# A change to a kernel

A Trainium2 kernel in raw Bass. Each change is traced through the code before it is run; then its result is given, and at the end why.

## The kernel

This version passes the check below. Parts that the changes do not touch are left out, as marked.

~~~python
from contextlib import ExitStack
import concourse.bass as bass
from concourse import mybir
F32 = mybir.dt.float32
BF16 = mybir.dt.bfloat16
I32 = mybir.dt.int32
U32 = mybir.dt.uint32
ALU = mybir.AluOpType
ACT = mybir.ActivationFunctionType
AX_X = mybir.AxisListType.X
P = 128
ALPHA = 0.2
NEG_INF = -9e15
EPS = 1e-5
def graph_attention_and_routed_experts(nc, x, adj, W, a_1, a_2, a_12, W_1, W_2, gate_w, gate_b, w1, b1, w2, b2,
                                       gamma, beta, out):
    G, N, D = x.shape
    TPG = N // P
    TILES = G * TPG
    TOK = G * N
    E, _, F = w1.shape
    FC = F // P
    K = 2
    assert D == P and N == 512 and FC == 2 and E == 16
    META = 1
    ROW = D + META
    TU = 16
    XS = 28
    YS = 16
    CH = 16
    BT = 4
    WS = 12
    NB = 8
    GROUPS = ((0, 10), (10, G))
    FULL = [(g1 - g0) * N * K // P for g0, g1 in GROUPS]
    REAL = [f + E - 1 for f in FULL]
    NT = sum(REAL)
    PLACES = [f + E for f in FULL]
    XT = sum(PLACES)
    SQ = 32
    XC = [-(-p // SQ) for p in PLACES]
    assert XT % TU == 0 and PLACES[0] % TU == 0
    TURNS = XT // TU
    BATCHES = -(-NT // BT)
    PER = 8
    SG = 3
    SD = 23
    YB = 6
    AB = 2
    VB = 4
    RB = 4
    PARTS = 3
    LAST_PARTS = ((0, 2), (2, 4))
    BURST = 4
    bins = [nc.dram_tensor(f"expert_bins_{u}", (sum(PLACES[:u + 1]) * P, ROW), F32, kind="Internal").ap()
            for u in range(2)]
    results = nc.dram_tensor("expert_results", (XT * P, D), F32, kind="Internal").ap()
    bias_parts = nc.dram_tensor("bias_parts", (PARTS, E, D), BF16, kind="Internal").ap()
    with ExitStack() as ctx:
        def sb(name, shape, dt=F32):
            return ctx.enter_context(nc.sbuf_tensor(name, shape, dt))
        def sem(name):
            return ctx.enter_context(nc.semaphore(name))
        bank = [ctx.enter_context(nc.psum_tensor(f"bank{i}", [P, 512], F32)) for i in range(8)]
        ident = sb("ident", [P, P])
        ident_bf = sb("ident_bf", [P, P], BF16)
        ones_bf = sb("ones_bf", [P, P], BF16)
        before_bf = sb("before_bf", [P, P], BF16)
        expert_no = sb("expert_no", [P, E])
        tile_row = sb("tile_row", [P, XT // SQ + 2])
        ones = sb("ones", [P, P])
        half = sb("half", [P, 2 * TPG])
        W_sb = sb("W_sb", [P, D])
        a12_sb = sb("a12_sb", [P, D])
        a1_sb = sb("a1_sb", [P, 1])
        a2_sb = sb("a2_sb", [P, 1])
        WT = sb("WT", [P, D])
        a12T = sb("a12T", [P, D])
        C_sb = sb("C_sb", [P, D])
        M_sb = sb("M_sb", [P, D])
        u1 = sb("u1", [P, 1])
        u2 = sb("u2", [P, 1])
        M_rows = sb("M_rows", [P, 2])
        W21 = sb("W21", [P, 2 * D])
        gate_sb = sb("gate_sb", [P, E])
        gate_bias = sb("gate_bias", [P, E])
        w2_sb = sb("w2_sb", [P, E * FC * D])
        b1_rows = sb("b1_rows", [E * FC, P])
        b1_cols = sb("b1_cols", [P, E * FC])
        b2_rows = sb("b2_rows", [E, D])
        b2_rest = sb("b2_rest", [E, 2, D])
        b2_part = sb("b2_part", [E, PARTS, D], BF16)
        b2_sum = sb("b2_sum", [PARTS * 32, E * D], BF16)
        gamma_all = sb("gamma_all", [P, D])
        beta_all = sb("beta_all", [P, D])
        x_sb = sb("x_sb", [P, TILES, D])
        row_min = sb("row_min", [P, TPG])
        row_sum = sb("row_sum", [P, TILES])
        gap = sb("gap", [P, TPG])
        gate_tanh = sb("gate_tanh", [P, TPG])
        with ExitStack() as graph_only:
            adj_sb = graph_only.enter_context(nc.sbuf_tensor("adj_sb", [P, TPG, N], I32))
            no_edge = graph_only.enter_context(nc.sbuf_tensor("no_edge", [P, TPG, N], BF16))
            relu4 = graph_only.enter_context(nc.sbuf_tensor("relu4", [P, 2, N], F32))
            prob = graph_only.enter_context(nc.sbuf_tensor("prob", [P, TPG, N], F32))
            vh = graph_only.enter_context(nc.sbuf_tensor("vh", [P, 2, TPG, 2 * D], F32))
            z = graph_only.enter_context(nc.sbuf_tensor("z", [P, TPG, D], F32))
            z_exp = graph_only.enter_context(nc.sbuf_tensor("z_exp", [P, TPG, D], F32))
        y = sb("y", [P, YS, D])
        yy = sb("yy", [P, YB, TPG, K * D])
        acc = sb("acc", [P, AB, TPG * D])
        feat = sb("feat", [P, TPG, D])
        featT = sb("featT", [P, 2, N])
        qT = sb("qT", [P, 2, N])
        probT = sb("probT", [P, TPG, N])
        rinv = sb("rinv", [P, TPG])
        bn = sb("bn", [P, 2 * TPG, 6])
        mv = sb("mv", [P, 2 * TPG, 2])
        var_eps = sb("var_eps", [P, 2 * TPG])
        rstd = sb("rstd", [P, 2 * TPG])
        feat_shift = sb("feat_shift", [P, TPG])
        row_out = sb("row_out", [P, RB, K, TPG, ROW])
        slots = sb("slots", [P, G, TPG, K], U32)
        x2T = sb("x2T", [P, N])
        logit = sb("logit", [P, TPG, E])
        top = sb("top", [P, TPG, 8])
        top_no = sb("top_no", [P, TPG, 8], U32)
        onehot = sb("onehot", [P, TPG * K, E])
        member = sb("member", [P, TPG, E], BF16)
        over = sb("over", [P, G + 1, E])
        tail_end = sb("tail_end", [P, G + 1, E])
        seg_end = sb("seg_end", [P, G, E])
        zeros = sb("zeros", [P, E])
        over_new = sb("over_new", [P, E])
        grown_up = sb("grown_up", [P, E], I32)
        grown = sb("grown", [P, E], I32)
        past_old = sb("past_old", [P, E])
        jump = sb("jump", [P, E])
        new_end = sb("new_end", [P, E])
        from_new = sb("from_new", [P, TPG, E])
        place = sb("place", [P, TPG, E])
        jumped = sb("jumped", [P, TPG, E])
        picked = sb("picked", [P, TPG * K, E])
        passed = [sb(f"passed{u}", [SQ, XC[u], (GROUPS[u][1] - GROUPS[u][0]) * E]) for u in range(2)]
        segment = [sb(f"segment{u}", [SQ, XC[u], SQ]) for u in range(2)]
        segment_row = [sb(f"segment_row{u}", [SQ, XC[u] * SQ]) for u in range(2)]
        segment_i = sb("segment_i", [1, XT], I32)
        expert_i = sb("expert_i", [1, XT], I32)
        xg = sb("xg", [P, XS, ROW])
        xgT = sb("xgT", [P, NB, P])
        w1_cur = sb("w1_cur", [P, WS, F])
        w1_all = sb("w1_all", [P, E, F])
        hidT = sb("hidT", [P, NB, F])
        final_mv = sb("final_mv", [P, VB, TPG, 2])
        final_var = sb("final_var", [P, VB, TPG])
        final_rstd = sb("final_rstd", [P, VB, TPG])
        final_root = sb("final_root", [P, VB, TPG])
        final_half = sb("final_half", [P, VB, TPG])
        s_early, s_gnn_w, s_late, s_const = sem("early_made"), sem("gnn_weights_loaded"), sem("late_loaded"), sem("constants_made")
        s_first_w, s_gate_w = sem("first_weights_loaded"), sem("gate_weights_loaded")
        s_M, s_u1, s_W21 = sem("query_weights_made"), sem("query_bias_steps"), sem("product_weights_centred")
        s_b1, s_b1_cols = sem("b1_transposed"), sem("b1_cols_copied")
        s_wt, s_wt_sb = sem("setup_matmul_done"), sem("setup_copied")
        s_x, s_adj = [sem(f"x_loaded_{u}") for u in range(3)], sem("adj_loaded")
        s_mask = sem("mask_made")
        s_bn, s_bn1, s_bn2 = sem("first_stats_made"), sem("feat_stats_made"), sem("row_stats_made")
        s_mv1, s_mv2 = sem("feat_variances_made"), sem("row_variances_made")
        s_rs1, s_rs2 = sem("feat_rstd_made"), sem("row_rstd_made")
        s_row_out, s_row_kept, s_slots = sem("row_out_copied"), sem("row_kept"), sem("slot_steps")
        s_pow = [sem("feat_rstd_step"), sem("row_rstd_step")]
        s_feat, s_x2n = sem("feat_made"), sem("rows_made")
        s_ft, s_ft_sb = sem("featT_done"), sem("featT_copied")
        s_qt, s_qt_sb = sem("qT_done"), sem("qT_copied")
        s_logit, s_fshift = sem("logits_done"), sem("feat_shift_made")
        s_hv, s_hv_sb = sem("vh_done"), sem("vh_copied")
        s_s, s_relu, s_em, s_exp = sem("scores_done"), sem("relu_made"), sem("masked_logits_made"), sem("prob_made")
        s_pt, s_pte, s_pto = sem("probT_done"), sem("probT_even_copied"), sem("probT_odd_copied")
        s_pv, s_z, s_e = sem("pv_done"), sem("z_made"), sem("elu_exp_made")
        s_zs, s_rinv = sem("z_steps"), sem("row_sums_inverted")
        s_x2t, s_x2t_sb = sem("x2T_done"), sem("x2T_copied")
        s_gate = sem("gate_steps")
        s_member, s_rank, s_slot = sem("member_made"), sem("rank_done"), sem("slots_made")
        s_bin = [sem(f"rows_in_bins_{r}") for r in range(RB)]
        s_tab, s_tab_done = sem("table_steps"), sem("table_made")
        s_blank, s_blank_bins = sem("blank_rows_made"), [[sem(f"bins_blanked_{u}_{c}") for c in range(PLACES[u] // CH)] for u in range(2)]
        s_blank_results = sem("unused_place_blanked")
        s_xg = [sem(f"tokens_loaded_{u}") for u in range(XS // BT)]
        s_tx, s_xgt = sem("xgT_done"), sem("xgT_copied")
        s_mm1, s_hr = sem("hidden_done"), sem("hidden_relu_made")
        s_w1 = sem("expert_w1_copied")
        s_mm2, s_y = sem("expert_out_done"), sem("expert_out_made")
        s_st = [sem(f"results_stored_{u}") for u in range(SG)]
        s_place = sem("places_made")
        s_gap, s_gtanh = sem("gap_made"), sem("gate_tanh_made")
        s_yy = [sem(f"results_loaded_{u}") for u in range(YB)]
        s_fvar = sem("final_var_made")
        s_sum, s_fs, s_beta = sem("tokens_summed"), sem("final_stats"), sem("beta_added")
        s_centred, s_fmv, s_frs, s_fo = sem("final_centred"), sem("final_mean_var"), sem("final_rstd"), sem("final_made")
        s_root, s_newton = sem("final_root_made"), sem("final_rstd_steps")
        s_out = sem("out_stored")
        s_b2, s_cut, s_parts = sem("b2_loaded"), sem("b2_cut_steps"), sem("b2_parts_stored")
        s_cleared, s_b2_sum = sem("b2_sum_cleared"), sem("b2_parts_loaded")
        s_yy_late, s_half_out = sem("late_results_loaded"), sem("last_half_made")
        s_settled = {name: sem(f"waited_{name}") for name in ("Pool", "DVE")}
        def wait_for(eng, s, value):
            if not isinstance(value, int) or value > 0:
                eng.wait_ge(s, value)
        def settle(eng):
            eng.sem_inc(s_settled[eng.engine.name], 1)
        def tiles_of(array, k):
            return array[:, k * TPG:(k + 1) * TPG] if isinstance(k, int) else array[:, bass.ds(k * TPG, TPG)]
        def xg_of(k):
            return x_sb[:, k * TPG:(k + 1) * TPG, :] if isinstance(k, int) else x_sb[:, bass.ds(k * TPG, TPG), :]
        def tile_at(array, k, i):
            t = k * TPG + i
            return array[:, bass.ds(t, 1)] if not isinstance(t, int) else array[:, t:t + 1]
        class Steps:
            def __init__(self, eng, s, turn, each, done=0):
                self.eng, self.s, self.turn, self.each, self.n = eng, s, turn, each, done
            def did(self, ins):
                ins.then_inc(self.s, 1)
                self.n += 1
            def wait(self):
                self.eng.wait_ge(self.s, self.turn * self.each + self.n)
            def end(self):
                assert self.n == self.each, (self.n, self.each)
        def turns(body, after=3):
            for k in range(-2, G + after):
                body(k, k % 2, k // 2)
        def has(k, back):
            return not isinstance(k, int) or 0 <= k - back < G
        named = [0]
        def int_registers(eng, table, at, n, high):
            named[0] += 1
            regs = [eng.alloc_register(f"{table.name}_{named[0]}_{i}") for i in range(n)]
            eng.reg_load(regs, table[0:1, bass.ds(at, n)] if not isinstance(at, int) else table[0:1, at:at + n])
            out = [nc.s_assert_within(eng.snap(r), 0, high, skip_runtime_bounds_check_because="made from counts")
                   for r in regs]
            return out, regs
        class TileNumbers:
            def __init__(self, eng, table, high):
                self.eng, self.table, self.high = eng, table, high
                self.held = {}
            def fetch(self, k):
                if k >= TURNS or k in self.held:
                    return
                old = self.held.pop(k - 2, None)
                if old is not None:
                    for r in old[1]:
                        self.eng.free_register(r)
                self.held[k] = int_registers(self.eng, self.table, k * TU, TU, self.high)
            def of(self, t):
                self.fetch(t // TU)
                return self.held[t // TU][0][t % TU]
            def ahead(self, t):
                if t % TU == TU // 2:
                    self.fetch(t // TU + 1)
        LAG = 3
        def pos(t):
            return t if t < REAL[0] else t - REAL[0] + PLACES[0]
        STATS = {g: 46 + 10 * g for g in range(G - 2)}
        CENTRE = {g: n + 1 for g, n in STATS.items()}
        FINAL = {g: n + 5 for g, n in STATS.items()}
        ROOT = {g: n + 7 for g, n in STATS.items()}
        STORE = {g: n + 28 for g, n in STATS.items()}
        def graph_at(t, where):
            found = [g for g, n in where.items() if n == t]
            return found[0] if found else None
        def begun(where, end):
            return sum(n < end for n in where.values())
        def group_of(t):
            u = 0 if t < REAL[0] else 1
            return (t - REAL[0] * u + 1) // PER + u * (REAL[0] // PER + 1)
        def last_tile(g):
            u = 0 if g < GROUPS[0][1] else 1
            return min(8 * (g - GROUPS[u][0] + 1) + E - 1, REAL[u]) - 1 + REAL[0] * u
        def tiles_for_gather(g, n):
            paced = last_tile(0) + 1 + (g * TPG * K + n) // BURST * (BURST + 1)
            return min(max(last_tile(g) + 1, paced), NT)
        def last_group(g):
            return group_of(last_tile(g))
        def chunks_used(u, g):
            def upto(n):
                return -(-min(8 * n + E - 1, REAL[u]) // CH) if n else 0
            n = g - GROUPS[u][0]
            return range(upto(n), upto(n + 1))
        TOKEN_BANKS, HIDDEN_BANKS, OUT_BANKS = (4, 5), (0, 1, 2, 3), (6, 7)
        ONE_OUT = 5
        def batch(b):
            return range(BT * b, min(BT * b + BT, NT))
        def loads(b):
            u = REAL[0]
            parts = (range(BT * b, min(BT * b + BT, u)), range(max(BT * b, u), batch(b)[-1] + 1))
            return [r for r in parts if len(r)]
        def loaded(eng, b):
            ring = XS // BT
            eng.wait_ge(s_xg[b % ring], 16 * sum(len(loads(c)) for c in range(b % ring, b + 1, ring)))
        def y_slot(t):
            return (pos(t) + 1) % YS
        def slot_user(t):
            return max((o for o in range(t) if pos(o) <= pos(t) - YS), default=-1)
        def stored_as(t):
            f = 0 if t < REAL[0] else REAL[0]
            return range(t, min(t + 2, f + REAL[f > 0])) if (t - f) % 2 else range(f, f + 1) if t == f else None
        def stored(eng, q):
            done = [t for t in range(NT) if stored_as(t) and group_of(t) <= q and group_of(t) % SG == q % SG]
            eng.wait_ge(s_st[q % SG], 16 * len(done))
        def pairs(b):
            return range(2 * b, 2 * b + len(batch(b)) // 2)
        def tokens_bank(b):
            return TOKEN_BANKS[b % 2]
        def hidden_bank(p):
            return HIDDEN_BANKS[p % 4]
        def out_bank(b):
            return OUT_BANKS[0] if b < ONE_OUT else OUT_BANKS[(b - ONE_OUT + 1) % 2]
        def out_user(b):
            return b - 1 if b < ONE_OUT else -1 if b == ONE_OUT else b - 2
        def xT_of(t):
            return bank[tokens_bank(t // BT)][:, t % BT * P:(t % BT + 1) * P]
        def hidden_of(t, c):
            o = t % 2 * F + c * P
            return bank[hidden_bank(t // 2)][:, o:o + P]
        def out_psum(t):
            return bank[out_bank(t // BT)][:, t % BT * D:(t % BT + 1) * D]
        def sums_of(g):
            return acc[:, g % AB, :]
        LATE = 5
        SPLIT_AT = 9
        CUTS = 5
        GATE_STEPS, SLOT_STEPS = 3, 6
        def bin_wait(eng, g):
            if g >= 0:
                eng.wait_ge(s_bin[g % RB], 16 * K * TPG * (g // RB + 1))
        block = ctx.enter_context(nc.Block())
        @block.sync
        def _(sp):
            x_v = x.rearrange("g (i p) d -> g p i d", p=P)
            adj_v = adj.rearrange("g (i p) j -> g p i j", p=P)
            def bcast(v, n):
                return v.rearrange("(a n) -> a n", a=1).to_broadcast((P, n))
            def load_x(g):
                sp.dma_start(xg_of(g), x_v[g]).then_inc(s_x[g % 3], 16)
            def load_adj(g):
                wait_for(sp, s_mask, g)
                sp.dma_start(adj_sb[:, :, :], adj_v[g]).then_inc(s_adj, 16)
            def blank(u, c):
                at = (c * CH + (PLACES[0] if u else 0)) * P
                sp.dma_start(bins[u][at:at + CH * P, :].rearrange("(p t) r -> p t r", p=P),
                             xg[:, 0:CH, :]).then_inc(s_blank_bins[u][c], 16)
            load_x(0)
            sp.dma_start(a2_sb[:, :], a_2).then_inc(s_first_w, 16)
# ... lines 352 to 389 left out
            def store(g):
                sp.wait_ge(s_fo, g + 1)
                sp.dma_start(out_v[g], xg_of(g)).then_inc(s_out, 16)
            def load_tokens(b):
                for r in loads(b):
                    u = 0 if r[0] < REAL[0] else 1
                    if r[0] in (0, REAL[0]):
                        for g in range(GROUPS[u][1] - RB, GROUPS[u][1]):
                            bin_wait(sp, g)
                    wait_for(sp, s_y, r[-1] - XS + 1)
                    v = r[0] % XS
                    sp.dma_start(xg[:, v:v + len(r), :],
                                 bins[u][pos(r[0]) * P:(pos(r[-1]) + 1) * P, :].rearrange("(t p) r -> p t r", p=P)).then_inc(
                        s_xg[r[0] // BT % (XS // BT)], 16)
            def store_results(t):
                r = stored_as(t)
                if r:
                    sp.wait_ge(s_y, r[-1] + 1)
                    v = y_slot(t)
                    sp.dma_start(results[pos(t) * P:(pos(r[-1]) + 1) * P, :].rearrange("(t p) d -> p t d", p=P),
                                 y[:, v:v + len(r), :]).then_inc(s_st[group_of(t) % SG], 16)
            for n in range(NT + SD):
                if n < NT and n % BT == 0:
                    load_tokens(n // BT)
                if n >= SD:
                    store_results(n - SD)
                if graph_at(n, STORE) is not None:
                    store(graph_at(n, STORE))
            for g in range(begun(STORE, NT + SD), G - 1):
                store(g)
            for c, (i0, i1) in enumerate(LAST_PARTS):
                sp.wait_ge(s_half_out, c + 1)
                sp.dma_start(out_v[G - 1][:, i0:i1, :], xg_of(G - 1)[:, i0:i1, :]).then_inc(s_out, 16)
            sp.wait_ge(s_out, 16 * (G + 1))
        @block.gpsimd
        def _(pool):
            nc.gpsimd.memset(ident[:, :], 0.0)
            nc.gpsimd.memset(before_bf[:, :], 1.0)
            nc.gpsimd.memset(ones_bf[:, :], 1.0)
            nc.gpsimd.memset(ones[:, :], 1.0)
            nc.gpsimd.memset(half[:, :], -0.5).then_inc(s_early, 1)
            pool.wait_ge(s_early, 1)
            nc.gpsimd.affine_select(ident[:, :], ident[:, :], [[-1, P]], ALU.not_equal, 1.0, base=0,
                                    channel_multiplier=1)
            nc.gpsimd.affine_select(before_bf[:, :], before_bf[:, :], [[1, P]], ALU.is_gt, 0.0, base=0,
                                    channel_multiplier=-1).then_inc(s_early, 1)
            pool.wait_ge(s_early, 2)
            nc.gpsimd.tensor_copy(ident_bf[:, :], ident[:, :])
            nc.gpsimd.iota(expert_no[:, :], [[1, E]], base=0, channel_multiplier=0,
                           allow_small_or_imprecise_dtypes=True)
            for u in range(2):
                at = XC[0] * u
                last = nc.gpsimd.iota(tile_row[:, at:at + XC[u]], [[P * SQ, XC[u]]], base=u * PLACES[0] * P,
                                      channel_multiplier=P, allow_small_or_imprecise_dtypes=True)
            last.then_inc(s_const, 1)
            def rstds(o, n, made, done):
                pool.wait_ge(made, n)
                settle(pool)
                nc.gpsimd.tensor_scalar(var_eps[:, o:o + TPG], mv[:, o:o + TPG, 1:2].rearrange("p a b -> p (a b)"), EPS,
                                        None, ALU.add).then_inc(s_pow[o // TPG], 1)
                pool.wait_ge(s_pow[o // TPG], n)
                if o == 0:
                    wait_for(pool, s_feat, n - 1)
                nc.gpsimd.tensor_tensor(rstd[:, o:o + TPG], var_eps[:, o:o + TPG], half[:, o:o + TPG],
                                        ALU.pow).then_inc(done, 1)
            def scatter_row(g, i, j):
                r = g % RB
                u = 0 if g < GROUPS[0][1] else 1
                if i == 0 and j == 0:
                    for c in chunks_used(u, g):
                        pool.wait_ge(s_blank_bins[u][c], 16)
                nc.gpsimd.indirect_dma_start(bins[u], bass.IndirectOffsetOnAxis(ap=slots[:, g, i, j:j + 1], axis=0),
                                             row_out[:, r, j, i, :], None).then_inc(s_bin[r], 16)
            def after_masked(k, i):
                if has(k, 0):
                    pool.wait_ge(s_em, k * TPG + i + 1)
            def after_prob(k, n):
                if has(k, 0):
                    pool.wait_ge(s_exp, k * TPG + n)
            def body(k, b, h):
                if k == 1:
                    nc.gpsimd.memset(b2_sum[:, :], 0.0).then_inc(s_cleared, 1)
                if k == G + 1:
                    rstds(TPG, k - 1, s_mv2, s_rs2)
                if has(k, 4):
                    pool.wait_ge(s_slot, k - 3)
                    pool.wait_ge(s_row_out, k - 3)
                    settle(pool)
                    scatter_row(k - 4, 0, 0)
                    after_masked(k, 0)
                    scatter_row(k - 4, 0, 1)
                    after_prob(k, 1)
                    scatter_row(k - 4, 1, 0)
                    after_masked(k, 1)
                    scatter_row(k - 4, 1, 1)
                if has(k, -2):
                    rstds(0, k + 3, s_mv1, s_rs1)
                if has(k, 4):
                    scatter_row(k - 4, 2, 0)
                if has(k, 2) and k <= G:
                    rstds(TPG, k - 1, s_mv2, s_rs2)
                if has(k, 4):
                    after_masked(k, 2)
                    scatter_row(k - 4, 2, 1)
                    after_masked(k, 3)
                    scatter_row(k - 4, 3, 0)
                    after_prob(k, 3)
                    scatter_row(k - 4, 3, 1)
            turns(body, 4)
            def gather_results(g):
                b, q = g % YB, last_group(g)
                for old in range(last_group(g - 1) + 1 if g else 0, q + 1):
                    stored(pool, old)
                wait_for(pool, s_sum, g - YB + 1)
                rows = (pos(max(t for t in range(NT) if group_of(t) == q)) + 1) * P
                for i in range(TPG):
                    for j in range(K):
                        pool.wait_ge(s_y, tiles_for_gather(g, i * K + j))
                        done = s_yy_late if g == G - 1 and i >= LAST_PARTS[1][0] else s_yy[b]
                        nc.gpsimd.indirect_dma_start(yy[:, b, i, j * D:(j + 1) * D], None, results[0:rows, :],
                                                     bass.IndirectOffsetOnAxis(ap=slots[:, g, i, j:j + 1],
                                                                               axis=0)).then_inc(done, 16)
            pool.wait_ge(s_blank_results, 16)
            for g in range(G):
                gather_results(g)
        @block.scalar
        def _(act):
            act.dma_start(W_sb[:, :], W).then_inc(s_first_w, 16)
            act.dma_start(a12_sb[:, :], a_12).then_inc(s_first_w, 16)
            act.preload_act_table(ACT.Exp)
            act.dma_start(W21[:, 0:D], W_2).then_inc(s_gnn_w, 16)
            act.dma_start(W21[:, D:2 * D], W_1).then_inc(s_gnn_w, 16)
            def copied(ins):
                ins.then_inc(s_wt_sb, 1)
            act.wait_ge(s_wt, 1)
            copied(nc.scalar.copy(WT[:, :], bank[0][:, 0:P]))
            copied(nc.scalar.copy(a12T[:, :], bank[0][:, P:2 * P]))
            act.wait_ge(s_wt, 2)
            copied(nc.scalar.copy(C_sb[:, :], bank[1][:, 0:D]))
            copied(nc.scalar.copy(u1[:, :], bank[1][:, D:D + 1]))
            copied(nc.scalar.copy(u2[:, :], bank[1][:, D + 1:D + 2]))
            def pt_copy(g, i):
                n = g * TPG + i
                act.wait_ge(s_pt, n + 1)
                wait_for(act, s_pv, n + 1 - TPG)
                nc.scalar.copy(probT[:, i, :], bank[2 + i % 2][:, :]).then_inc(s_pto if i % 2 else s_pte, 1)
            def relu(k, i):
                act.wait_ge(s_s, k * TPG + i + 1)
                nc.scalar.activation(relu4[:, i % 2, :], bank[i % 2][:, :], ACT.Relu, scale=4.0).then_inc(s_relu, 1)
            def exps(k, i):
                act.wait_ge(s_em, k * TPG + i + 1)
                nc.scalar.activation(prob[:, i, :], prob[:, i, :], ACT.Exp, bias=row_min[:, i:i + 1], scale=-1.0,
                                     accum_out=tile_at(row_sum, k, i)).then_inc(s_exp, 1)
            def elu_exp(g):
                act.wait_ge(s_z, g + 1)
                nc.scalar.activation(z_exp[:, :, :], z[:, :, :], ACT.Exp).then_inc(s_e, 1)
            def rows_copy(g):
                act.wait_ge(s_x2t, g + 1)
                nc.scalar.copy(x2T[:, :], bank[7][:, :]).then_inc(s_x2t_sb, 1)
            def products_copy(k, b):
                for pair in range(2):
                    act.wait_ge(s_hv, 2 * k + pair + 1)
                    if pair == 0:
                        wait_for(act, s_z, k - 1)
                    nc.scalar.copy(vh[:, b, 2 * pair:2 * pair + 2, :].rearrange("p a b -> p (a b)"),
                                   bank[4 + pair][:, :]).then_inc(s_hv_sb, 1)
            def features_copy(g, b):
                act.wait_ge(s_ft, g + 1)
                nc.scalar.activation(featT[:, b, :], bank[4][:, :], ACT.Identity, bias=ones[:, 0:1]).then_inc(s_ft_sb, 1)
            def queries_copy(g, b):
                act.wait_ge(s_qt, g + 1)
                if g == 0:
                    act.wait_ge(s_u1, 2)
                nc.scalar.activation(qT[:, b, :], bank[5][:, :], ACT.Identity, bias=u1[:, :]).then_inc(s_qt_sb, 1)
            def rows_out(g):
                act.wait_ge(s_x2n, g + 1)
                nc.scalar.copy(row_out[:, g % RB, 1, :, 0:D], row_out[:, g % RB, 0, :, 0:D]).then_inc(s_row_out, 1)
            def features(g):
                act.wait_ge(s_fshift, g + 1)
                wait_for(act, s_ft, g)
                for c in range(TPG):
                    last = nc.scalar.activation(feat[:, c, :], x_sb[:, g * TPG + c, :], ACT.Identity,
                                                bias=feat_shift[:, c:c + 1], scale=rstd[:, c:c + 1])
                last.then_inc(s_feat, 1)
            def gate_weights(g):
                act.wait_ge(s_gap, g + 1)
                nc.scalar.activation(gate_tanh[:, :], gap[:, :], ACT.Tanh, scale=-0.5).then_inc(s_gtanh, 1)
                act.wait_ge(s_gtanh, g + 1)
                for j in range(K):
                    nc.scalar.activation(row_out[:, g % RB, j, :, D:D + 1].rearrange("p a b -> p (a b)"), gate_tanh[:, :],
                                         ACT.Identity, bias=ones[:, 0:1], scale=1.0 - 2.0 * j)
            def body(k, b, h):
                if has(k, 0):
                    relu(k, 0)
                if has(k, 1):
                    pt_copy(k - 1, 0)
                if has(k, 0):
                    relu(k, 1)
                    exps(k, 0)
                if has(k, 3):
                    rows_copy(k - 3)
                if has(k, 1):
                    pt_copy(k - 1, 1)
                if has(k, 0):
                    products_copy(k, b)
                if has(k, 1):
                    pt_copy(k - 1, 2)
                    pt_copy(k - 1, 3)
                if has(k, 2):
                    elu_exp(k - 2)
                if has(k, 0):
                    exps(k, 1)
                    relu(k, 2)
                if has(k, -1):
                    features_copy(k + 1, 1 - b)
                if has(k, 3):
                    gate_weights(k - 3)
                    rows_out(k - 3)
                if has(k, 0):
                    relu(k, 3)
                if has(k, 0):
                    exps(k, 3)
                if has(k, -1):
                    queries_copy(k + 1, 1 - b)
                if has(k, 0):
                    exps(k, 2)
                if has(k, -2):
                    features(k + 2)
            turns(body, 0)
            experts = TileNumbers(act, expert_i, E - 1)
            def tokens_copy(b):
                act.wait_ge(s_tx, b + 1)
                wait_for(act, s_mm1, 2 * b - 2)
                n, o = len(batch(b)), BT * b % NB
                nc.scalar.copy(xgT[:, o:o + n, :].rearrange("p a d -> p (a d)"),
                               bank[tokens_bank(b)][:, 0:n * P]).then_inc(s_xgt, 1)
# ... lines 626 to 636 left out
            def final_root_of(g):
                act.wait_ge(s_fvar, g + 1)
                nc.scalar.activation(final_root[:, g % VB, :], final_var[:, g % VB, :], ACT.Sqrt).then_inc(s_root, 1)
# ... lines 640 to 656 left out
            for b in range(1, BATCHES):
# ... lines 658 to 672 left out
                for t in batch(b):
                    if graph_at(t, ROOT) is not None:
                        final_root_of(graph_at(t, ROOT))
            for g in range(begun(ROOT, NT), G - 1):
                final_root_of(g)
            for c, (i0, i1) in enumerate(LAST_PARTS):
# ... lines 679 to 682 left out
        def _(pe):
            mm = nc.tensor.matmul
            def keep_warm(n):
                for _ in range(n):
                    mm(bank[7][:, 0:P], ident[:, :], ident[:, :], start=True, stop=True)
# ... lines 688 to 702 left out
            def prob_transposes(g, i):
                pe.wait_ge(s_exp, g * TPG + i + 1)
                wait_for(pe, s_pto if i % 2 else s_pte, g * 2 + i // 2)
                for c in range(TPG):
                    last = nc.tensor.transpose(bank[2 + i % 2][:, c * P:(c + 1) * P], prob[:, i, c * P:(c + 1) * P],
                                               ident[:, :])
                last.then_inc(s_pt, 1)
            def scores(k, b, i):
                if i == 0:
                    pe.wait_ge(s_mask, k + 1)
                    pe.wait_ge(s_qt_sb, k + 1)
                wait_for(pe, s_em, k * TPG + i - 1)
                mm(bank[i % 2][:, :], ident_bf[:, :], no_edge[:, i, :], start=True, stop=False)
                mm(bank[i % 2][:, :], qT[:, b, i * P:(i + 1) * P], featT[:, b, :], start=False, stop=True).then_inc(s_s, 1)
# ... lines 717 to 725 left out
            def ranks(g):
                pe.wait_ge(s_member, g + 1)
                for a in range(TPG + 1):
                    o = bank[7][:, E * (a + 1):E * (a + 2)]
                    for c in range(a):
                        last = mm(o, ones_bf[:, :], member[:, c, :], start=(c == 0), stop=(a == TPG and c == a - 1))
                    if a < TPG:
                        last = mm(o, before_bf[:, :], member[:, a, :], start=(a == 0), stop=True)
                last.then_inc(s_rank, 1)
            def features_products(k, b):
                pe.wait_ge(s_ft_sb, k + 1)
# ... lines 737 to 744 left out
            def rows_transposes(g):
                pe.wait_ge(s_x2n, g + 1)
                wait_for(pe, s_slot, g)
                for c in range(TPG):
                    last = nc.tensor.transpose(bank[7][:, c * P:(c + 1) * P], row_out[:, g % RB, 0, c, 0:D], ident[:, :])
                last.then_inc(s_x2t, 1)
            def logits(g):
                pe.wait_ge(s_x2t_sb, g + 1)
                if g == 0:
                    pe.wait_ge(s_gate_w, 16 * 2)
                for c in range(TPG):
                    last = mm(bank[7][:, E * (c + 1):E * (c + 2)], x2T[:, c * P:(c + 1) * P], gate_sb[:, :],
                              start=True, stop=True)
                last.then_inc(s_logit, 1)
            def features_transposes(g):
                pe.wait_ge(s_feat, g + 1)
                wait_for(pe, s_hv_sb, 2 * g - 1)
                for i in range(TPG):
                    last = nc.tensor.transpose(bank[4][:, i * P:(i + 1) * P], feat[:, i, :], ident[:, :])
                last.then_inc(s_ft, 1)
            def queries(g, b):
                pe.wait_ge(s_ft_sb, g + 1)
                wait_for(pe, s_hv_sb, 2 * g)
                mm(bank[5][:, :], M_sb[:, :], featT[:, b, :], start=True, stop=True).then_inc(s_qt, 1)
            def query_sums():
                pe.wait_ge(s_M, 3)
                mm(bank[0][:, 0:1], M_sb[:, :], ones[:, 0:1], start=True, stop=True).then_inc(s_wt, 1)
            def body(k, b, h):
                if has(k, 1):
                    prob_transposes(k - 1, 0)
                if has(k, 0):
                    scores(k, b, 0)
                if has(k, 1):
                    prob_transposes(k - 1, 1)
                if has(k, 0):
                    scores(k, b, 1)
                if has(k, 3):
                    rows_transposes(k - 3)
                if has(k, 0):
                    features_products(k, b)
                if has(k, 3):
                    logits(k - 3)
                if has(k, 1):
                    prob_transposes(k - 1, 2)
                    prob_transposes(k - 1, 3)
                    values(k - 1, 1 - b, 0)
                if has(k, 0):
                    scores(k, b, 2)
                if has(k, -1):
                    features_transposes(k + 1)
                if k == -1:
                    query_sums()
                    keep_warm(3)
                if has(k, 3):
                    ranks(k - 3)
                if has(k, 0):
                    scores(k, b, 3)
                if has(k, 1):
                    values(k - 1, 1 - b, 1)
                if has(k, -1):
                    queries(k + 1, 1 - b)
                if k == -1:
                    keep_warm(3)
                if k == G - 1:
                    pe.wait_ge(s_late, 16 * LATE)
                    pe.wait_ge(s_hv_sb, 2 * G)
                    nc.tensor.transpose(bank[5][:, 0:E * FC], b1_rows[:, :], ident[0:E * FC, 0:E * FC]).then_inc(s_b1, 1)
                if has(k, 1):
                    values(k - 1, 1 - b, 2)
                    values(k - 1, 1 - b, 3)
# ... lines 815 to 821 left out
            def tokens_transposes(b):
                if b < 2:
                    pe.wait_ge(*graph_reads[tokens_bank(b)])
                wait_for(pe, s_xgt, b - 1)
                loaded(pe, b)
                for t in batch(b):
                    last = nc.tensor.transpose(xT_of(t), xg[:, t % XS, 0:D], ident[:, :])
                last.then_inc(s_tx, 1)
# ... lines 830 to 841 left out
            def second(b):
                if out_user(b) < 0:
                    pe.wait_ge(*graph_reads[out_bank(b)])
                else:
                    pe.wait_ge(s_y, BT * out_user(b) + BT)
                for t in batch(b):
                    e = experts.of(pos(t))
# ... lines 849 to 891 left out
        def _(dve):
            V = nc.vector
            def xt(k, i):
                t = k * TPG + i
                return x_sb[:, t, :] if isinstance(t, int) else x_sb[:, bass.ds(t, 1), :].rearrange("p a d -> p (a d)")
            def mask(k):
                dve.wait_ge(s_adj, 16 * (k + 1))
                wait_for(dve, s_s, k * TPG)
                V.tensor_scalar(no_edge[:, :, :], adj_sb[:, :, :], 0.0, NEG_INF, ALU.is_le, ALU.mult).then_inc(s_mask, 1)
            def stats(k, o, s_stats, s_made):
                settle(dve)
# ... lines 903 to 912 left out
            def scores(k, i):
                dve.wait_ge(s_relu, k * TPG + i + 1)
                wait_for(dve, s_pt, (k - 1) * TPG + i + 1)
                settle(dve)
                V.tensor_tensor_reduce(prob[:, i, :], bank[i % 2][:, :], relu4[:, i % 2, :], -ALPHA, 3e38,
                                       ALU.add, ALU.min, row_min[:, i:i + 1]).then_inc(s_em, 1)
            def inverse_sums(g):
                dve.wait_ge(s_exp, (g + 1) * TPG)
                V.reciprocal(rinv[:, :], tiles_of(row_sum, g)).then_inc(s_rinv, 1)
            def elu_parts(g, b):
                dve.wait_ge(s_rinv, g + 1)
                dve.wait_ge(s_pv, (g + 1) * TPG)
                for i in range(TPG):
                    last = V.scalar_tensor_tensor(out=z[:, i, :], in0=bank[6][:, i * P:(i + 1) * P],
                                                  scalar=rinv[:, i:i + 1], in1=vh[:, b, i, D:2 * D], op0=ALU.mult,
                                                  op1=ALU.add)
                last.then_inc(s_z, 1)
            def elu_sum(g):
                zs = Steps(dve, s_zs, g, 2)
                dve.wait_ge(s_z, g + 1)
                zs.did(V.scalar_tensor_tensor(out=xg_of(g), in0=z[:, :, :], scalar=0.0, in1=xg_of(g),
                                              op0=ALU.max, op1=ALU.add))
                dve.wait_ge(s_e, g + 1)
                zs.wait()
                zs.did(V.scalar_tensor_tensor(out=xg_of(g), in0=z_exp[:, :, :], scalar=1.0, in1=xg_of(g),
                                              op0=ALU.min, op1=ALU.add))
                zs.wait()
                zs.end()
            def feature_shift(g):
                dve.wait_ge(s_rs1, g + 1)
                wait_for(dve, s_feat, g)
                V.scalar_tensor_tensor(out=feat_shift[:, :], in0=mv[:, 0:TPG, 0:1].rearrange("p a b -> p (a b)"), scalar=-1.0,
                                       in1=rstd[:, 0:TPG], op0=ALU.mult, op1=ALU.mult).then_inc(s_fshift, 1)
            def rows(g):
                dve.wait_ge(s_rs2, g + 1)
                bin_wait(dve, g - RB)
                for i in range(TPG):
                    last = V.tensor_scalar(row_out[:, g % RB, 0, i, 0:D], xt(g, i), mv[:, TPG + i, 0:1],
                                           rstd[:, TPG + i:TPG + i + 1], ALU.subtract, ALU.mult)
                last.then_inc(s_x2n, 1)
            def query_weights():
                dve.wait_ge(s_wt_sb, 5)
                dve.wait_ge(s_wt, 3)
                V.tensor_reduce(M_rows[:, 0:1], bank[2][:, 0:D], AX_X, ALU.add).then_inc(s_M, 1)
                dve.wait_ge(s_M, 1)
                V.tensor_scalar(M_rows[:, 1:2], M_rows[:, 0:1], u2[:, 0:1], -1.0 / D, ALU.subtract, ALU.mult).then_inc(s_M, 1)
                dve.wait_ge(s_M, 2)
                V.tensor_scalar(M_sb[:, :], bank[2][:, 0:D], M_rows[:, 1:2], None, ALU.add).then_inc(s_M, 1)
# ... lines 961 to 969 left out
            def first_stats(g):
                dve.wait_ge(s_x[g % 3], 16 * (g // 3 + 1))
                stats(g, 0, s_bn1, s_mv1)
# ... lines 973 to 985 left out
            def body(k, b, h):
                if k == -2:
                    first_stats(0)
                    feature_shift(0)
                    query_weights()
                    query_bias()
                    return
                if k == -1:
                    first_stats(1)
                    mask(0)
                    feature_shift(1)
                    return
                if k == SPLIT_AT:
                    bias_cut()
                if has(k, 0):
                    scores(k, 0)
                if has(k, 2):
                    elu_parts(k - 2, b)
                if has(k, 0):
                    scores(k, 1)
                if has(k, -2):
                    first_stats(k + 2)
                if k == GROUPS[0][1] + 3:
                    tile_table(0)
                if has(k, 3):
                    gate(k - 3)
                if has(k, 2):
                    elu_sum(k - 2)
                    stats(k - 2, TPG, s_bn2, s_mv2)
                if has(k, 1):
                    inverse_sums(k - 1)
                if has(k, 0):
                    scores(k, 2)
                    scores(k, 3)
                if has(k, -2):
                    feature_shift(k + 2)
                if has(k, -1):
                    mask(k + 1)
                if has(k, 3):
                    slot(k - 3)
                if has(k, 2) and k < G:
                    rows(k - 2)
                if k == G - 2:
                    dve.wait_ge(s_late, 16 * LATE)
                    dve.wait_ge(s_tab_done, 1)
                    experts.fetch(0)
                if k == G - 1:
                    for t in range(4):
                        weights_copy(t)
                    dve.wait_ge(s_b1, 1)
                    V.tensor_copy(b1_cols[:, :], bank[5][:, 0:E * FC]).then_inc(s_b1_cols, 1)
            def gate(g):
                s = Steps(dve, s_gate, g, GATE_STEPS)
                dve.wait_ge(s_logit, g + 1)
                if g == 0:
                    dve.wait_ge(s_gate_w, 16 * 2)
# ... lines 1042 to 1045 left out
                for i in range(TPG):
                    last = V.max(top[:, i, :], logit[:, i, :])
                s.did(last)
                s.wait()
# ... lines 1050 to 1061 left out
                oh = onehot[:, :, :].rearrange("p (a k) e -> p a k e", k=K)
                V.tensor_tensor(member[:, :, :], oh[:, :, 0, :], oh[:, :, 1, :], ALU.add).then_inc(s_member, 1)
                s.end()
            def slot(g):
                s, u = Steps(dve, s_slots, g, SLOT_STEPS), 0 if g < GROUPS[0][1] else 1
                counted = bank[7][:, (TPG + 1) * E:(TPG + 2) * E]
                def each(a):
                    return a.rearrange("p (a e) -> p a e", a=1).to_broadcast((P, TPG, E))
                dve.wait_ge(s_rank, g + 1)
                V.scalar_tensor_tensor(out=grown_up[:, :], in0=over[:, g, :], scalar=float(P - 1), in1=counted,
                                       op0=ALU.add, op1=ALU.add)
# ... lines 1073 to 1092 left out
                if g + 1 < GROUPS[u][1]:
                    V.tensor_tensor(tail_end[:, g + 1, :], tail_end[:, g, :], new_end[:, :], ALU.max)
                s.wait()
                V.tensor_tensor(place[:, :, :], place[:, :, :], jumped[:, :, :], ALU.add).then_inc(s_place, 1)
# ... lines 1097 to 1125 left out
            def weights_copy(t):
                e = experts.of(pos(t))
                wait_for(dve, s_mm1, (t - WS) // 2 + 1)
                V.tensor_copy(w1_cur[:, t % WS, :], w1_all[:, bass.ds(e, 1), :].rearrange("p a f -> p (a f)")).then_inc(s_w1, 1)
            def weights_copies(b):
                for t in batch(b):
                    weights_copy(t)
                    experts.ahead(pos(t))
# ... lines 1134 to 1142 left out
            def add_beta(g):
                V.scalar_tensor_tensor(out=xg_of(g), in0=xg_of(g), scalar=-1.0,
                                       in1=beta_all[:, :].rearrange("p (a d) -> p a d", a=1).to_broadcast((P, TPG, D)),
                                       op0=ALU.add, op1=ALU.add).then_inc(s_beta, 1)
            def out_of(t):
                v = t % XS
                dve.wait_ge(s_mm2, t // BT + 1)
                o = slot_user(t)
                if o >= 0 and (slot_user(t - 1) < 0 or group_of(o) != group_of(slot_user(t - 1))):
                    stored(dve, group_of(o))
                V.scalar_tensor_tensor(out=y[:, y_slot(t), :], in0=out_psum(t), scalar=xg[:, v, D:D + 1], in1=xg[:, v, 0:D],
                                       op0=ALU.mult, op1=ALU.add).then_inc(s_y, 1)
            def final_stats(g):
                dve.wait_ge(s_yy[g % YB], 16 * TPG * K * (g // YB + 1))
# ... lines 1157 to 1163 left out
            def final_variance(g):
                dve.wait_ge(s_fs, g + 1)
                for i in range(TPG):
                    r = V.bn_aggr(final_mv[:, g % VB, i, :], bn[:, i, :])
                r.then_inc(s_fmv, 1)
            def variance_eps(g):
                dve.wait_ge(s_fmv, g + 1)
                V.tensor_scalar(final_var[:, g % VB, :], final_mv[:, g % VB, :, 1:2].rearrange("p a b -> p (a b)"), K * K * EPS,
                                None, ALU.add).then_inc(s_fvar, 1)
            def centre(g):
                for i in range(TPG):
                    o = sums_of(g)[:, i * P:(i + 1) * P]
                    r = V.scalar_tensor_tensor(out=o, in0=o, scalar=final_mv[:, g % VB, i, 0:1], in1=gamma_all[:, :],
                                               op0=ALU.subtract, op1=ALU.mult)
                r.then_inc(s_centred, 1)
            def final_sum(g):
                dve.wait_ge(s_frs, g + 1)
                dve.wait_ge(s_centred, g + 1)
                dve.wait_ge(s_beta, g + 1)
                for i in range(TPG):
                    r = V.scalar_tensor_tensor(out=xt(g, i), in0=sums_of(g)[:, i * P:(i + 1) * P],
                                               scalar=final_rstd[:, g % VB, i:i + 1], in1=xt(g, i), op0=ALU.mult, op1=ALU.add)
                r.then_inc(s_fo, 1)
# ... lines 1187 to 1212 left out
            stats(g, TPG, s_bn2, s_mv2)
            for t in range(NT):
                b = t // BT
                if t % BT == 0:
# ... lines 1217 to 1227 left out
                if t == 17:
                    tile_table(1)
                if 18 <= t < 18 + 2 * G and t % 2:
                    add_beta((t - 18) // 2)
                if graph_at(t, STATS) is not None:
                    final_stats(graph_at(t, STATS))
                    final_variance(graph_at(t, STATS))
                    variance_eps(graph_at(t, STATS))
                if graph_at(t, CENTRE) is not None:
                    centre(graph_at(t, CENTRE))
# ... lines 1238 to 1240 left out
            def last_part(c, i0, i1):
# ... lines 1242 to 1285 left out
                r.then_inc(s_half_out, 1)
            first, centred, ended = begun(STATS, NT), begun(CENTRE, NT), begun(FINAL, NT)
            for g in range(ended, G - 1):
                if g >= first:
# ... lines 1290 to 1298 left out
_INS = ["x", "adj", "L0_gnn_W", "L0_gnn_a_1", "L0_gnn_a_2", "L0_gnn_a_12", "L0_gnn_W_1", "L0_gnn_W_2", "L0_ffn_gate_w",
        "L0_ffn_gate_b", "L0_ffn_w1", "L0_ffn_b1", "L0_ffn_w2", "L0_ffn_b2", "L0_ffn_gamma", "L0_ffn_beta"]
def kernel(**inputs):
# ... lines 1302 to 1307 left out
    for name in _INS:
        a = _np.ascontiguousarray(inputs[name])
        arrays[f"in_{name}_dram"] = a
        args.append(nc.dram_tensor(f"in_{name}_dram", a.shape, _mybir.dt.from_np(a.dtype), kind="ExternalInput").ap())
    out = nc.dram_tensor("out_0_dram", arrays["in_x_dram"].shape, _mybir.dt.float32, kind="ExternalOutput").ap()
# ... lines 1313 to 1316 left out
~~~

## The check

Each version is built for the chip and then run in the instruction-level simulator with its race detector on. The run must end, and the outputs must be finite and agree with the reference within bounds. A version can fail by a data race, a semaphore race, a deadlock, NaN or inf, wrong values, a read of memory that it has not written, or a refusal by the build. The simulator fills memory that was never written with NaN and refuses most reads of bytes that still belong to an earlier tile.

## Change 1, to the kernel above

~~~diff
--- before.py
+++ after.py
@@ -51,7 +51,7 @@
     RB = 4
     PARTS = 3
     LAST_PARTS = ((0, 2), (2, 4))
-    BURST = 4
+    PAUSE_BEHIND, PAUSE, PAUSED = (1,), 480, 11
     bins = [nc.dram_tensor(f"expert_bins_{u}", (sum(PLACES[:u + 1]) * P, ROW), F32, kind="Internal").ap()
             for u in range(2)]
     results = nc.dram_tensor("expert_results", (XT * P, D), F32, kind="Internal").ap()
@@ -118,6 +118,7 @@
         mv = sb("mv", [P, 2 * TPG, 2])
         var_eps = sb("var_eps", [P, 2 * TPG])
         rstd = sb("rstd", [P, 2 * TPG])
+        idle_sb = sb("idle", [P, PAUSE], BF16)
         feat_shift = sb("feat_shift", [P, TPG])
         row_out = sb("row_out", [P, RB, K, TPG, ROW])
         slots = sb("slots", [P, G, TPG, K], U32)
@@ -191,6 +192,7 @@
         s_mm2, s_y = sem("expert_out_done"), sem("expert_out_made")
         s_st = [sem(f"results_stored_{u}") for u in range(SG)]
         s_place = sem("places_made")
+        s_pause = sem("pauses_over")
         s_gap, s_gtanh = sem("gap_made"), sem("gate_tanh_made")
         s_yy = [sem(f"results_loaded_{u}") for u in range(YB)]
         s_fvar = sem("final_var_made")
@@ -258,7 +260,7 @@
         LAG = 3
         def pos(t):
             return t if t < REAL[0] else t - REAL[0] + PLACES[0]
-        STATS = {g: 46 + 10 * g for g in range(G - 2)}
+        STATS = {g: 48 + 12 * g for g in range(G - 2)}
         CENTRE = {g: n + 1 for g, n in STATS.items()}
         FINAL = {g: n + 5 for g, n in STATS.items()}
         ROOT = {g: n + 7 for g, n in STATS.items()}
@@ -274,9 +276,6 @@
         def last_tile(g):
             u = 0 if g < GROUPS[0][1] else 1
             return min(8 * (g - GROUPS[u][0] + 1) + E - 1, REAL[u]) - 1 + REAL[0] * u
-        def tiles_for_gather(g, n):
-            paced = last_tile(0) + 1 + (g * TPG * K + n) // BURST * (BURST + 1)
-            return min(max(last_tile(g) + 1, paced), NT)
         def last_group(g):
             return group_of(last_tile(g))
         def chunks_used(u, g):
@@ -460,12 +459,20 @@
                         pool.wait_ge(s_blank_bins[u][c], 16)
                 nc.gpsimd.indirect_dma_start(bins[u], bass.IndirectOffsetOnAxis(ap=slots[:, g, i, j:j + 1], axis=0),
                                              row_out[:, r, j, i, :], None).then_inc(s_bin[r], 16)
+                if g >= G - 4:
+                    pause(j)
+            pauses = [0]
+            def pause(j):
+                if j in PAUSE_BEHIND:
+                    wait_for(pool, s_pause, pauses[0])
+                    nc.gpsimd.memset(idle_sb[:, :], 0.0).then_inc(s_pause, 1)
+                    pauses[0] += 1
             def after_masked(k, i):
                 if has(k, 0):
                     pool.wait_ge(s_em, k * TPG + i + 1)
-            def after_prob(k, n):
-                if has(k, 0):
-                    pool.wait_ge(s_exp, k * TPG + n)
+            def after_step(k, s):
+                if has(k, 0):
+                    pool.wait_ge(s, k - 2)
             def body(k, b, h):
                 if k == 1:
                     nc.gpsimd.memset(b2_sum[:, :], 0.0).then_inc(s_cleared, 1)
@@ -478,22 +485,22 @@
                     scatter_row(k - 4, 0, 0)
                     after_masked(k, 0)
                     scatter_row(k - 4, 0, 1)
-                    after_prob(k, 1)
+                    after_masked(k, 1)
                     scatter_row(k - 4, 1, 0)
-                    after_masked(k, 1)
+                    after_step(k, s_logit)
                     scatter_row(k - 4, 1, 1)
                 if has(k, -2):
                     rstds(0, k + 3, s_mv1, s_rs1)
                 if has(k, 4):
                     scatter_row(k - 4, 2, 0)
+                    after_step(k, s_member)
+                    scatter_row(k - 4, 2, 1)
+                    after_step(k, s_rank)
+                    scatter_row(k - 4, 3, 0)
                 if has(k, 2) and k <= G:
                     rstds(TPG, k - 1, s_mv2, s_rs2)
                 if has(k, 4):
-                    after_masked(k, 2)
-                    scatter_row(k - 4, 2, 1)
                     after_masked(k, 3)
-                    scatter_row(k - 4, 3, 0)
-                    after_prob(k, 3)
                     scatter_row(k - 4, 3, 1)
             turns(body, 4)
             def gather_results(g):
@@ -504,11 +511,13 @@
                 rows = (pos(max(t for t in range(NT) if group_of(t) == q)) + 1) * P
                 for i in range(TPG):
                     for j in range(K):
-                        pool.wait_ge(s_y, tiles_for_gather(g, i * K + j))
+                        pool.wait_ge(s_y, min(last_tile(g) + 1 + i * K + j, NT))
                         done = s_yy_late if g == G - 1 and i >= LAST_PARTS[1][0] else s_yy[b]
                         nc.gpsimd.indirect_dma_start(yy[:, b, i, j * D:(j + 1) * D], None, results[0:rows, :],
                                                      bass.IndirectOffsetOnAxis(ap=slots[:, g, i, j:j + 1],
                                                                                axis=0)).then_inc(done, 16)
+                        if g < PAUSED:
+                            pause(j)
             pool.wait_ge(s_blank_results, 16)
             for g in range(G):
                 gather_results(g)
~~~

### Trace

1. Hunks, in the diff's order.
 - `BURST` goes; `PAUSE_BEHIND, PAUSE, PAUSED = (1,), 480, 11` arrives.
 - New SBUF tensor `idle_sb`, [128, 480] bf16, 960 bytes per partition.
 - New semaphore `s_pause`.
 - `STATS` goes from `46 + 10 * g` to `48 + 12 * g`; `CENTRE`, `FINAL`, `ROOT` and `STORE` follow it.
 - `tiles_for_gather` goes.
 - `scatter_row` calls `pause(j)` for `g >= G - 4`; `after_prob` is replaced by `after_step`, which waits on `s_logit`, `s_member` or `s_rank`.
 - In the Pool body the pacing waits between the scatters change, and `rstds(TPG, k - 1, ...)` moves behind scatters (2,1) and (3,0).
 - The gather waits on `s_y` for `min(last_tile(g) + 1 + i * K + j, NT)`, and pauses when `g < PAUSED`.

2. Sizes. `FULL[0]` is 80, `REAL[0]` 95, `PLACES[0]` 96. G is not printed. G = 16 satisfies `XT % TU == 0`, giving `REAL[1]` 63, NT 158 and XT 160, and is used below.

3. Space. Tensors up to `gate_tanh` come to about 63,684 bytes per partition. The region of `graph_only` is 36,864 bytes, and `y`, `yy` and `acc` (8192 + 24576 + 4096) total exactly 36,864, so they overlay it. Tensors from `feat` on come to about 104,976. The total is 205,524, or 206,484 with `idle_sb`, against about 208 KiB (the usable size the Trainium skill's SBUF page gives). About 6 KB remains. Does the new tensor shift the overlay? It is declared after `rstd`, beyond `acc`, so the aliasing is unchanged.

4. `pause`. The first call has `pauses[0]` = 0, so `wait_for` emits nothing; the memset increments `s_pause` to 1. The next waits for 1 before rewriting the same bytes. Scatters of graphs 12 to 15 make 16 pauses, gathers 0 to 10 make 44, and the last wait is for 59. Only this memset increments the semaphore, one at a time. Nobody reads `idle_sb`. A bf16 memset of SBUF on GpSimd touches no PSUM. The list `pauses` is bound before `turns(body, 4)` runs.

5. Did the removed `after_prob` waits protect data? A scatter reads `row_out` and `slots`. The waits `pool.wait_ge(s_slot, k - 3)` and `pool.wait_ge(s_row_out, k - 3)` remain before the first scatter of graph k-4. Slot reuse is guarded by `bin_wait(dve, g - RB)` in `rows`. The removed waits named only attention steps of graph k, so they were pacing.

6. Can `after_step(k, s_logit)` block for ever? At k = 4 it waits for 2, the increment of `logits(1)`, which PE issues in body 4. That needs `s_x2n` 2 from `rows(1)` in DVE body 3, which needs `s_rs2` 2, made by Pool in body 3 through `rstds(TPG, 2, ...)`. All lie before the wait. At k = 15 the value is 13, for `logits(12)`, with `s_rs2` 13 made in body 14. For k >= G, `has(k, 0)` is false and no such wait is issued.

7. `after_step(k, s_member)` waits for `gate(k - 3)`. On DVE that follows `scores` 0 and 1, `elu_parts(k - 2)` and `first_stats(k + 2)`, none of which waits on `s_rs2`. The old wait before scatter (2,1) was `s_em` for row 2, which comes later on DVE than `gate`, so at k = 13 passing `tile_table(0)` was required there already. The bodies of `tile_table` and parts of `gate` are left out and not guessed at.

8. `after_step(k, s_rank)` now stands before `rstds(TPG, k - 1, ...)`. Does `ranks(k - 3)` need that result? PE before it runs `features_transposes(k + 1)`, which needs `s_feat` k+2, from ACT `features(k + 1)` in body k-1, from `feature_shift(k + 1)`, from Pool `rstds(0, k + 2, ...)` in body k-1. `scores(k, b, 2)` needs only `s_em` of row 0. The printed consumer of `s_rs2` k-1 in the turn is `rows(k - 2)`, at the end of DVE body k, feeding PE in body k+1. No cycle closes. The delayed `rstds` also precedes `after_masked(k, 3)`, and DVE issues `scores(k, 3)` before `rows`.

9. Does the delayed `rstds` read overwritten `mv`? `stats(k - 2, TPG, ...)` writes that half once per turn. The next writing comes in DVE body k+1, after `rows(k - 2)` has waited for `s_rs2`. `rstd[TPG:]` is rewritten only once `s_mv2` k-1 shows that DVE is past `rows(k - 3)`.

10. Gather waits. Data safety needs `stored(pool, old)` through `last_group(g)`, which stays; the wait on `s_y` of at least `last_tile(g) + 1` stays too. Graph 0 waits for 23 to 30 tiles; graph 9 for 95 to 102; graph 15 for min(158 + n, 158) = 158. The GPSIMD page says Pool instructions in sequence are no barrier, but the gathers' consumers wait on `s_yy`.

11. Could DVE wait in `final_stats` for a gather that needs tiles not yet made? Graph 0: needs 30, `STATS` 48. Graph 8: needs 94, `STATS` 144. Graph 9: needs 102, `STATS` 156. Graph 10 needs 125 and its `STATS` 168 lies after the tile loop. The margin is 18 at least, no smaller than the former one at graph 9 (118 against 136).

12. SP stores. `STORE[0]` is 76; store(0) waits for `FINAL[0]` at tile 53. By then SP has stored through tile 54 and loaded through batch 19. Gather 0 needs tiles through 22. `STORE[8]` is 172, waiting for `FINAL[8]` at 149; gather 8 needs tile 86, stored near n = 109. `begun(STORE, 181)` is 9 and the remaining stores follow the loop. DVE at tile 149 needs slot user 133, already issued.

13. Residues and tail. New `STATS`, `FINAL` and `ROOT` are 0, 1 and 3 modulo 4. The old graph 1 had 56, 61 and 63, the same residues, so ACT and DVE meet at batch places used before. The tail has `first` 10, `centred` 10, `ended` 9, against 12, 12 and 11 before: the same relation, one graph centred but not ended. Parts of the tail are left out. `acc` alternates every 12 tiles, and a final sum comes 5 tiles after its stats, ahead of the slot's reuse after 24 tiles. `add_beta` of graph 0 is at tile 19, ahead of 53.

14. Shared `s_yy[g % YB]`: gather g waits for `s_sum` g-5 before reusing the slot, unchanged. Shared `s_st`: DVE's wait for the slot user two groups back orders later stores whatever Pool's pace.

15. Weighing. No printed line yields a fault. The riskiest point is the `s_rank` wait ahead of `rstds(TPG, ...)`; it is closed by `rows(k - 2)` standing at the end of DVE body k, behind `gate(k - 3)`, with `ranks(k - 3)` fed through that `gate(k - 3)` by `rows(k - 3)` of the previous turn. The forecast is that the check is passed.

Verdict before the run: it passes the check (chance of passing: 89 in 100).

### Result

The version passed the check. It also gave the right result on a Trainium2 chip.

## Why change 1 passed

A near version failed with a data race:

~~~text
RaceCondition: Single-core race (core 0)
WRITE(y) without proper synchronization with prior op WRITE(adj_sb) which is Pool instruction #187, but this WRITE is only synchronized with Pool instructions through #185.
Prior Instruction I-1033 :  PL Memset wait:S[pauses_over]>=3 out=[dt.int32@adj_sb_set:[[2048, 128], [1, 480]]] mode=Const constant=0  update:S[pauses_over]++1
[cut]
~~~

From that version to this one:

~~~diff
--- before.py
+++ after.py
@@ -119,4 +119,5 @@
         var_eps = sb("var_eps", [P, 2 * TPG])
         rstd = sb("rstd", [P, 2 * TPG])
+        idle_sb = sb("idle", [P, PAUSE], BF16)
         feat_shift = sb("feat_shift", [P, TPG])
         row_out = sb("row_out", [P, RB, K, TPG, ROW])
@@ -460,6 +461,4 @@
                                              row_out[:, r, j, i, :], None).then_inc(s_bin[r], 16)
                 if g >= G - 4:
-                    if g == G - 4 and i == 0 and j == 0:
-                        pool.wait_ge(s_mask, G)
                     pause(j)
             pauses = [0]
@@ -467,5 +466,5 @@
                 if j in PAUSE_BEHIND:
                     wait_for(pool, s_pause, pauses[0])
-                    nc.gpsimd.memset(adj_sb[:, 0, 0:PAUSE], 0).then_inc(s_pause, 1)
+                    nc.gpsimd.memset(idle_sb[:, :], 0.0).then_inc(s_pause, 1)
                     pauses[0] += 1
             def after_masked(k, i):
~~~

The easiest place to break was the memory that the pause writes. `y`, declared after the `graph_only` block closes, reuses the bytes of `adj_sb`: each is 8192 bytes per partition. The passing version declares `idle_sb = sb("idle", [P, PAUSE], BF16)` after `rstd`, outside that block. Only `nc.gpsimd.memset(idle_sb[:, :], 0.0)` touches it, and `wait_for(pool, s_pause, pauses[0])` orders each memset behind the last.

The near version wrote `adj_sb[:, 0, 0:PAUSE]`, which is 480 int32 or 1920 bytes, over `y` slots 0 to 2 and most of 3. Its `pool.wait_ge(s_mask, G)` ordered the memset after the mask's reads of `adj_sb`. Nothing shown made the later `y` writer wait for `s_pause`. The message names I-1033, waiting for `pauses_over` at 3 and so the fourth pause, as Pool instruction #187; the write of `y` was ordered only through #185. The writer's line is cut from the message; it is likely the Vector engine's `scalar_tensor_tensor` in `out_of`, whose first slot is 1.

The rule, from the code's scoping and the message: tensors sharing bytes under two names need an order between their writers. The reordered pacing waits close no cycle in the printed lines.

The trace in hindsight. The forecast was right. Steps 3 and 4 decided it: step 3 found that `y`, `yy` and `acc` overlay the `graph_only` region and that `idle_sb` lies beyond, and step 4 that nobody else touches it. Step 8 closed the deadlock risk of the `s_rank` wait. The recount gives 36,864 bytes for each side of the overlay, 206,484 in total, 60 pauses with a last wait for 59, and a gather margin of 18 tiles. Step 2 took G = 16 from divisibility, not from a printed line. Steps 7 and 13 leaned on bodies left out (`tile_table`, `gate`, the tail). The pass settles those doubts for the check, and the reported chip run gave the right result.

To carry over. When filler writes are added to pace an engine, check whose bytes the target shares under other names and whether each later writer waits for the filler; a wait covering only the old name's readers is not enough.
